# A change to a kernel

A Trainium2 kernel in raw Bass. Each change is traced through the code before it is run; then its result is given, and at the end why.

## The inputs

From the reference program:

~~~python
kernel_name = 'mk_prb_d1_jaxref_r4_b0a03f'
~~~

The reference program's inputs, by name, type and shape:

~~~text
L0_attn_x: float32 [1, 4096, 256]
L0_attn_Wq: float32 [256, 256]
L0_attn_Wk: float32 [256, 256]
L0_attn_Wv: float32 [256, 256]
L0_ffn_gate_w: float32 [8, 256]
L0_ffn_gate_b: float32 [8]
L0_ffn_w1: float32 [8, 256, 352]
L0_ffn_b1: float32 [8, 352]
L0_ffn_w3: float32 [8, 256, 352]
L0_ffn_b3: float32 [8, 352]
L0_ffn_w2: float32 [8, 352, 256]
L0_ffn_b2: float32 [8, 256]
L0_ffn_sw1: float32 [256, 352]
L0_ffn_sb1: float32 [352]
L0_ffn_sw3: float32 [256, 352]
L0_ffn_sb3: float32 [352]
L0_ffn_sw2: float32 [352, 256]
L0_ffn_sb2: float32 [256]
~~~

## The kernel

This version passes the check below. Parts that the changes do not touch are left out, as marked.

~~~python
import concourse.bass as bass
from concourse import mybir
from contextlib import ExitStack
T = 4096
D = 256
H = 16
HD = D // H
E = 8
NS = E + 1
F = 352
P = 128
EPS = 1e-5
NT = T // P
QC = 512
CH = 256
NCH = T // QC
TPC = QC // P
TPU = CH // P
DT = D // P
NJ = 2 * DT
NP_ = 2
SROW = 3 * HD
ROWS = SROW + NP_
SHIFT = 2 * HD
HALF = P // 2
ENERGY_SCALE = 1.0 / 16.0
BOUND_LIMIT = 40.0 * 16.0
SB = 3
NPB = 8
SETTLE = 10
QCH = 4
KB = 4
KTB = NT // KB
GS = 2 * NT
GH = 2 * GS
SWEEPS = 2 * H
VC = HD + 1
VW = 32
FT = [128, 128, 96]
VE = D + E
HEAD0_K = 8 * 16
HEAD_K = 4 * 16
HEAD_Q = 16 * 16
TOP = 2
ST = (TOP * T + E * (CH - 1)) // CH
SH = T // CH
UNITS = SH + ST
SA = 8
SZ = SA + ST
FIRST_VALUES = 12
FIRST_GROUPS = 2 * FIRST_VALUES + 3
UNIT_VALUES = 18
UNIT_GROUPS = 2 * UNIT_VALUES
TANH_AT = 39
JOINS = 5
SCATTERS = 3
LATE_LOADS = {0: 2, 1: 3, 3: 4, 6: 5, 11: 6, 16: 7}
BL = 32
NB_ = QC // BL
ROW_LOADS = 4
W13 = 2 * DT * F
W2C = 3 * D
GB = 3
GATHER_FROM = FIRST_GROUPS + SZ * UNIT_GROUPS + 24
GATHER_STEP = 3
X_LOADS = (0, 4, 8, 16, 24, NT)
WARM = 20
FIRST = NCH // 2
XRING = 4
PAIRS = NT // 2
SIDE_PAIR = 5
LATE_PAIR = 10
INNER = PAIRS - 2
LN_GROUPS = ((0, 4), (4, 8), (8, 12), (12, 16), (16, 24), (24, NT))
LN_LOAD = (0, 1, 2, 2, 3, 4)
def shared(u):
    return u < SA or SZ <= u < UNITS
def routed(u):
    return SA <= u < SZ
def width(u):
    return min(CH, BL * (SZ - u)) if routed(u) else CH
def part_of_tokens(u):
    return u if u < SA else u - ST
def unit_start(u):
    return FIRST_GROUPS + u * UNIT_GROUPS
def shared_loads(u):
    return sum(1 for v in range(u + 1) if shared(v) and v % 2 == u % 2)
def key_job(c):
    return 4 * c if c < FIRST else 4 * FIRST + DT * (c - FIRST)
def query_job(c):
    return 4 * c + DT if c < FIRST else 4 * FIRST + DT * c
def pair_bank(n):
    if n >= INNER:
        return 6
    if n < LATE_PAIR:
        return 0 if n < SIDE_PAIR else 4
    return 2 * ((n - LATE_PAIR) % 3)
def late_bank(m):
    return 2 + m % 3
def score_buffer(turn, g):
    return (turn * GH + g) % SB
def prob_slot(g):
    return g % NPB
def layer_program(nc, x, wqT, wkT, wvT, gT, gate_b, w1, w3, w2, b13, b2, ident, hones, prefix, ones, steps_c, out):
# ... lines 105 to 109 left out
    ALU = mybir.AluOpType
    ACT = mybir.ActivationFunctionType
    AX = mybir.AxisListType.X
    ds = bass.ds
    ctx = ExitStack()
    with ctx:
        def sb(name, shape, dt):
            return ctx.enter_context(nc.sbuf_tensor(name, shape, dt))
        def sem(name):
            return ctx.enter_context(nc.semaphore(name))
        qk_parts = nc.dram_tensor("qk_parts", (NP_, 2 * D, T), f32, kind="Internal").ap()
        qshift_parts = nc.dram_tensor("qshift_parts", (NP_, H, T), f32, kind="Internal").ap()
        xnT_rows = nc.dram_tensor("xnT_rows", (D, T), f32, kind="Internal").ap()
        slot_x = nc.dram_tensor("slot_x", (ST * CH, D), f32, kind="Internal").ap()
        slot_y = nc.dram_tensor("slot_y", (ST * CH, D), f32, kind="Internal").ap()
# ... lines 125 to 158 left out
        with ExitStack() as fallback:
            q_every = fallback.enter_context(nc.sbuf_tensor("q_every", [P, T], f32r))
            q_tile = fallback.enter_context(nc.sbuf_tensor("q_tile", [P, P], f32r))
        with ExitStack() as front:
            first_cols = front.enter_context(nc.sbuf_tensor("first_cols", [P, 3072], f32))
            wqk_lo = front.enter_context(nc.sbuf_tensor("wqk_lo", [P, 2, DT, D], f32r))
            wqk_hi = front.enter_context(nc.sbuf_tensor("wqk_hi", [P, 2, DT, D], f32r))
            wvg_lo = front.enter_context(nc.sbuf_tensor("wvg_lo", [P, DT, VE], f32r))
            wvg_hi = front.enter_context(nc.sbuf_tensor("wvg_hi", [P, DT, VE], f32r))
# ... lines 168 to 171 left out
        with ExitStack() as stage:
            x_parts = stage.enter_context(nc.sbuf_tensor("x_parts", [P, XRING * 2 * DT * QC], f32r))
            part_a = stage.enter_context(nc.sbuf_tensor("part_a", [P, 2 * NP_ * DT * QC], f32))
            x_full = stage.enter_context(nc.sbuf_tensor("x_full", [P, 2 * DT * QC], f32))
            part_q = stage.enter_context(nc.sbuf_tensor("part_q", [P, NP_ * DT * QC], f32))
# ... lines 177 to 216 left out
        PS = ctx.enter_context(nc.psum_tensor("PS", [P, 8 * QC], f32))
        def bank(b, n=1):
            return PS[:, b * QC:(b + n) * QC]
# ... lines 220 to 335 left out
        N_CONST = 4
        N_CONST2 = 6
        def stored(c):
            return (c // 2 + 1) * (16 * NP_)
        F_BANK = 6
        O_BANK = 7
        def f_half(w):
            return PS[:, F_BANK * QC + w * CH:F_BANK * QC + (w + 1) * CH]
        q_cols = qk_parts.rearrange("s p (w c i r n) -> s p w c i r n", w=2, c=QCH, i=2, r=2)
        shift_cols = qshift_parts.rearrange("s h (w c i r n) -> s h w c i r n", w=2, c=QCH, i=2, r=2)
        def load_q_rows(queue, h, sweep, landed):
            for r in range(2):
                for i in range(2):
                    dst = q_ring[r * HALF:r * HALF + ROWS, sweep, i * QC:(i + 1) * QC].bitcast(f32)
                    for s in range(2):
                        queue.dma_start(dst[s * HD:(s + 1) * HD], q_cols[s, ds(h * HD, HD), sweep, :, i, r, :]).then_inc(landed, 16)
                    queue.dma_start(dst[SHIFT + NP_:ROWS], q_cols[0, ds(h * HD, HD), sweep, :, i, r, :]).then_inc(landed, 16)
        def load_q_shift(queue, h, sweep, landed):
            for r in range(2):
                for i in range(2):
                    dst = q_ring[r * HALF + SHIFT:r * HALF + SHIFT + NP_, sweep, i * QC:(i + 1) * QC].bitcast(f32)
                    queue.dma_start(dst, shift_cols[:, ds(h, 1), sweep, :, i, r, :].rearrange("s h c n -> (s h) c n")).then_inc(landed, 16)
        def store_shift(queue, half):
            rows = slice(half * HALF, (half + 1) * HALF)
            cols = slice(half * T // 2, (half + 1) * T // 2)
            for s in range(NP_):
                queue.wait_ge(s_s1, NP_ * half + s + 1)
                queue.dma_start(qshift_parts[s, :, cols].rearrange("h (c t) -> c h t", c=FIRST), spart[rows, s, :].bitcast(f32)).then_inc(s_sst[half], 16)
        block = ctx.enter_context(nc.Block())
        @block.sync
        def _(sp):
            def load_x(i):
                lo, hi = X_LOADS[i], X_LOADS[i + 1]
                sp.dma_start(resid[:, lo:hi, :], x_v[:, lo:hi, :]).then_inc(s_x[i], 16)
# ... lines 370 to 384 left out
            def load_k_chunk(n):
                for r in range(2):
                    dst = k_stack[r * HALF:r * HALF + ROWS, n * QC:(n + 1) * QC].bitcast(f32)
                    sp.dma_start(dst[0:SHIFT],
                                 qk_parts[0, D:D + HD, n * QC:(n + 1) * QC].unsqueeze(0).to_broadcast([2, HD, QC])).then_inc(s_k[n // 2], 16)
                    sp.dma_start(dst[SHIFT + NP_:ROWS], qk_parts[1, D:D + HD, n * QC:(n + 1) * QC]).then_inc(s_k[n // 2], 16)
            def load_k_rows(h, i):
                cols = slice(i * KTB * P, (i + 1) * KTB * P)
                for r in range(2):
                    dst = k_stack[r * HALF:r * HALF + ROWS, cols].bitcast(f32)
                    sp.dma_start(dst[0:SHIFT],
                                 qk_parts[0, ds(D + h * HD, HD), cols].unsqueeze(0).to_broadcast([2, HD, KTB * P])).then_inc(s_k[i], 16)
                    sp.dma_start(dst[SHIFT + NP_:ROWS], qk_parts[1, ds(D + h * HD, HD), cols]).then_inc(s_k[i], 16)
            x_rows = xnT_rows.rearrange("(t p) n -> p t n", p=P)
            def store_keys(c):
                for s, ready in enumerate((s_hi, s_res)):
                    sp.wait_ge(ready, key_job(c) + DT)
                    sp.dma_start(store_v[s][:, DT:2 * DT, c * QC:(c + 1) * QC], key_part[c % 2][:, s, :, :].bitcast(f32)).then_inc(s_kst[c % 2], 16)
            def store_queries(c):
                for s, ready in enumerate((s_hi, s_res)):
                    sp.wait_ge(ready, query_job(c) + DT)
                    landed = s_qst[c % 2] if c < FIRST else s_qlate[c - FIRST]
                    sp.dma_start(store_v[s][:, 0:DT, c * QC:(c + 1) * QC], query_part[c][:, s, :, :].bitcast(f32)).then_inc(landed, 16)
# ... lines 408 to 454 left out
            def expert_of(u):
                if shared(u):
                    return 0
                if u == SA:
                    sp.wait_ge(s_pos, 2)
                return sp.value_load(tile_slot[0:1, u - SA:u - SA + 1], min_val=1, max_val=E)
            def load_up(u):
                sp.wait_ge(s_w13, u)
                if u >= 2:
                    sp.wait_ge(s_prod, 3 * (u - 1))
                slot = expert_of(u)
                sp.dma_start(w13_raw[:, 0, :, :], w1[ds(slot, 1), :, :].rearrange("e (t p) n -> p (e t) n", p=P)).then_inc(s_w13r, 16)
                sp.dma_start(w13_raw[:, 1, :, :], w3[ds(slot, 1), :, :].rearrange("e (t p) n -> p (e t) n", p=P)).then_inc(s_w13r, 16)
                sp.dma_start(bias_sb[:, u % 2, :], b13[ds(slot, 1), :, :].rearrange("e p n -> (e p) n")).then_inc(s_b[u % 2], 16)
            def load_down(u):
                if u == 0:
                    sp.wait_ge(s_wz, 1)
                else:
                    sp.wait_ge(s_w2, u)
                slot = expert_of(u)
                sp.dma_start(w2_raw[:, 0:2, :], w2[ds(slot, 1), 0:2 * P, :].rearrange("e (t p) n -> p (e t) n", p=P)).then_inc(s_w2r, 16)
                sp.dma_start(w2_raw[0:FT[2], 2, :], w2[ds(slot, 1), 2 * P:F, :].rearrange("e p n -> (e p) n")).then_inc(s_w2r, 16)
                sp.dma_start(w2_raw[FT[2]:FT[2] + 1, 2, :], b2[ds(slot, 1), :]).then_inc(s_w2r, 16)
            def load_slots(u):
                sp.wait_ge(s_xboth, u - 1)
                if u == SA:
                    for half in range(2):
                        sp.wait_ge(s_scat[half], 16 * TPU * TOP * SH // 2)
                rows = slot_x[(u - SA) * CH:(u - SA + 1) * CH, :].rearrange("(b r) (t g c) -> g r t b c", r=BL, t=DT, c=BL)
                for g in range(P // BL):
                    dst = slot_in[g * BL:(g + 1) * BL, u % 2, :].rearrange("p (t b c) -> p t b c", t=DT, c=BL)
                    sp.dma_start(dst, rows[g]).then_inc(s_slots[u % 2], 16)
            def next_queries(h, sweep):
                sp.wait_ge(s_scores, h * GH + (sweep + 1) * GS + sweep * SETTLE)
                load_q_rows(sp, h + 1, sweep, s_q[sweep])
                load_q_shift(sp, h + 1, sweep, s_q[sweep])
            def next_keys(h, i):
                sp.wait_ge(s_scores, h * GH + GS + 2 * KTB * (i + 1) + (SETTLE if i == KB - 1 else 0))
                load_k_rows(h + 1, i)
            def zero_rows(lo, hi):
                for i in range(lo, hi):
                    sp.wait_ge(s_scores, 10 + i)
                    sp.dma_start(slot_x[i * CH:(i + 1) * CH, :].rearrange("(p a) d -> p (a d)", p=P), zeros[:, :]).then_inc(s_zst, 16)
            loaded = [0]
            def head_loads(limit):
                while loaded[0] < 6 * (H - 1):
                    h, n = loaded[0] // 6, loaded[0] % 6
                    if h * GH + GS + (0, 16, 32, 48, 64 + SETTLE, 64 + SETTLE)[n] >= limit:
                        return
                    if n == 0:
                        next_queries(h, 0)
                    elif n < 5:
                        next_keys(h, n - 1)
                    else:
                        next_queries(h, 1)
                    loaded[0] += 1
# ... lines 511 to 527 left out
            head_loads(H * GH)
            sp.wait_ge(s_resid, SH + SWEEPS - 2)
            for c in range(QCH):
                sp.wait_ge(s_used, (c + 1) * TPC)
                sp.dma_start(out_v[:, c * TPC:(c + 1) * TPC, :], resid[:, c * TPC:(c + 1) * TPC, :]).then_inc(s_out, 16)
            for c in range(QCH, NCH):
                sp.wait_ge(s_used, (c + 1) * TPC)
                sp.wait_ge(s_yc, SZ + 2 * (c - QCH) + 2)
                sp.dma_start(out_v[:, c * TPC:(c + 1) * TPC, 0:D - HD], resid[:, c * TPC:(c + 1) * TPC, 0:D - HD]).then_inc(s_out, 16)
            sp.wait_ge(s_resid, SH + SWEEPS)
            for c in range(QCH, NCH - 2):
                sp.dma_start(out_v[:, c * TPC:(c + 1) * TPC, D - HD:D], resid[:, c * TPC:(c + 1) * TPC, D - HD:D]).then_inc(s_out, 16)
            sp.wait_ge(s_out, 16 * (NCH + QCH))
        @block.tensor
        def _(pe):
# ... lines 543 to 549 left out
            def turn_first():
                for t in range(TPC):
                    pe.wait_ge(s_first, t + 1)
                    for dt in range(DT):
                        last = pe.transpose(bank(dt)[:, t * P:(t + 1) * P], xn[:, 0, t, dt * P:(dt + 1) * P], ident_sb[:, :])
                last.then_inc(s_tr, 1)
                turned[0] += 1
            def turn_xn(c):
                pe.wait_ge(s_xn, c)
                if c:
                    pe.wait_ge(s_xt, DT * c)
                    pe.wait_ge(s_xh, DT * c)
                if paired[0]:
                    pe.wait_ge(s_vc, min(paired[0], SIDE_PAIR))
                for dt in range(DT):
                    for t in range(TPC):
                        last = pe.transpose(bank(dt)[:, t * P:(t + 1) * P], xn[:, c % 2, t, dt * P:(dt + 1) * P], ident_sb[:, :])
                last.then_inc(s_tr, 1)
                turned[0] += 1
            def first_project(w, i):
                for dt in range(DT):
                    pe.wait_ge(s_xt, dt + 1)
                    cols = xfull[:, 0, dt, :]
                    if w == 0:
                        cols = cols.rearrange("p (t j r) -> p j t r", t=TPC, j=QCH)
                    last = pe.matmul(bank(4 - 2 * w + i), wqk[:, w, dt, i * P:(i + 1) * P], cols, start=(dt == 0), stop=(dt == DT - 1))
                last.then_inc(s_qk, 1)
            def project(c, w, i, b):
                cols = slice(i * P, (i + 1) * P)
                def moving(buf, dt):
                    return buf[:, dt, :] if w else buf[:, dt, :].rearrange("p (t j r) -> p j t r", t=TPC, j=QCH)
# ... lines 581 to 589 left out
            def keys(c, i):
                if c == 1 and i == 0:
                    pe.wait_ge(s_wl, 1)
                pe.wait_ge(s_res, key_job(c - 1) + i + 1)
                project(c, 1, i, 2 + i)
            def queries(c, i):
                pe.wait_ge(s_res, query_job(c - 1) + i + 1)
                project(c, 0, i, 4 + i)
            def late_queries(c, i):
                m = (c - FIRST) * DT + i
                pe.wait_ge(s_res, key_job(NCH - 1) + m + 1 if m < DT else query_job(FIRST) + m - 2)
                if m == 2:
                    pe.wait_ge(s_vc, LATE_PAIR)
                project(c, 0, i, late_bank(m))
            def key_norms(c):
                pe.wait_ge(s_sq, key_job(c) + DT)
                own = slice(P - H - H * c, 2 * P - H - H * c)
                for dt in range(DT):
                    last = pe.matmul(bank(7), hones_b[:, dt, own], sq[:, 1, dt, :],
                                     start=(c == 0 and dt == 0), stop=(c == NCH - 1 and dt == DT - 1))
                last.then_inc(s_nk, 1)
            def query_norms(c):
                pe.wait_ge(s_sq, query_job(c) + DT)
                own = slice(P - H - H * c, 2 * P - H - H * c)
                for dt in range(DT):
                    last = pe.matmul(bank(6 if c < FIRST else 5), hones_b[:, dt, own], sq[:, 0, dt, :],
                                     start=(c % FIRST == 0 and dt == 0), stop=(c % FIRST == FIRST - 1 and dt == DT - 1))
                last.then_inc(s_nq, 1)
# ... lines 618 to 667 left out
                    query_norms(FIRST - 1)
                if c < NCH - 1:
                    turn_xn(c + 1)
                if c == FIRST:
                    value_rows(5)
                keys(c, 1)
                value_rows(c + 2)
                key_norms(c)
            late_queries(4, 0)
            late_queries(4, 1)
            pe.wait_ge(s_mk, 1)
            pe.transpose(bank(7)[0:1, 0:P], kmax[:, 0:1], ident_sb[:, :]).then_inc(s_kt, 1)
            late_queries(5, 0)
            query_norms(4)
            late_queries(5, 1)
            pe.wait_ge(s_krow, 1)
            pe.matmul(bank(7)[:, P:P + 1], krow[0:1, 0:P], ones_sb[0:1, 0:1], start=True, stop=True).then_inc(s_kb, 1)
            late_queries(6, 0)
            query_norms(5)
            late_queries(6, 1)
            late_queries(7, 0)
            query_norms(6)
            late_queries(7, 1)
            value_rows(10)
            query_norms(7)
            value_rows(11)
            pe.wait_ge(s_gcol, 1)
            pe.transpose(bank(6)[0:1, 0:P], qbound[:, 1:2], ident_sb[:, :]).then_inc(s_grow, 1)
            for n in range(12, INNER):
                value_rows(n)
            pe.wait_ge(s_kone, 2)
            pe.wait_ge(s_flag, 1)
            flag = pe.value_load(flag_i[0:1, 0:1], min_val=0, max_val=1)
            with pe.If(flag):
                pe.wait_ge(s_vc, INNER)
                pe.wait_ge(s_qzero, 1)
                with pe.Fori(0, H) as h:
                    pe.wait_ge(s_gload, h * 64 + 64)
                    pe.sem_inc(s_pass, 1)
                    with pe.Fori(0, NT) as t:
                        pe.wait_ge(s_gq, h * NT + t + 1)
                        for half in range(2):
                            for n in range(4):
                                col = (4 * half + n) * QC
                                last = pe.matmul(bank(4 * half + n), q_tile[0:ROWS, :], k_stack[0:ROWS, col:col + QC],
                                                 start=True, stop=True)
                            last.then_inc(s_gs, 1)
                        pe.wait_ge(s_gr, h * (2 * NT) + (t * 2 + 2))
                        pe.sem_inc(s_pass, 1)
                pe.wait_ge(s_loop, H * NT)
                for t in range(NT):
                    last = pe.transpose(PS[0:H, t * P:(t + 1) * P], nmax[:, t, :], ident_sb[:, :])
                last.then_inc(s_gt, 1)
                pe.wait_ge(s_shift, NCH)
                pe.wait_ge(s_again, 4 * 16)
            def scores(h, turn, g):
                sweep, i = g // GS, g % 2
                kt = g % GS // 2
                if g % GS == 0:
                    if h == 0 and sweep == 0:
                        pe.wait_ge(s_qfirst, HEAD_Q)
                    else:
                        pe.wait_ge(s_q[sweep], (h + sweep) * HEAD_Q)
                if sweep == 0 and kt % KTB == 0 and i == 0:
                    pe.wait_ge(s_k[kt // KTB], h * HEAD_K + HEAD0_K)
                for r in range(2):
                    rows = slice(r * HALF, r * HALF + ROWS)
                    last = pe.matmul(bank(2 * score_buffer(turn, g) + r), k_stack[rows, kt * P:(kt + 1) * P],
                                     q_ring[rows, sweep, i * QC:(i + 1) * QC], start=True, stop=True)
                last.then_inc(s_scores, 1)
            def values(h, sweep, kt):
                n = h * 2 + sweep
                if kt == 0 and n:
                    pe.wait_ge(s_osb, n)
                if sweep == 0 and kt % KTB == 0:
                    pe.wait_ge(s_vh, h * KB + (kt // KTB + 1))
                for j in range(QCH):
                    slot = prob_slot(sweep * GS + 2 * kt + j // 2)
                    last = pe.matmul(bank(O_BANK)[VW * j:VW * (j + 1), :], v_head[:, kt, :],
                                     probs[:, slot, (j % 2) * QC:(j % 2 + 1) * QC], start=(kt == 0), stop=(kt == NT - 1))
                if kt == NT - 1:
                    last.then_inc(s_pv, 1)
                elif sweep == 1 and kt % KTB == KTB - 1:
                    last.then_inc(s_pvb, 1)
            def up(u, j, w):
                n = 0
                for dt in range(DT):
                    for a, b in ((w13_hi, x_hi), (w13_hi, x_lo), (w13_lo, x_hi)):
                        last = pe.matmul(f_half(w)[0:FT[j], 0:width(u)], a[u % 2][:, w, dt, j * P:j * P + FT[j]],
                                         b[:, dt * CH:dt * CH + width(u)], start=(n == 0), stop=(n == 3 * DT - 1))
                        n += 1
                return last
            def down(u, t):
                n = 0
                own = min(P, width(u) - t * P)
                for j in range(3):
                    rows = FT[j] + (j == 2)
                    for a, b in ((hid_hi, w2_hi), (hid_hi, w2_lo), (hid_lo, w2_hi)):
                        last = pe.matmul(f_half(t)[0:own, :], a[0:rows, j, t * P:t * P + own], b[0:rows, j, :], start=(n == 0), stop=(n == 8))
                        n += 1
                if (t + 1) * P >= width(u):
                    last.then_inc(s_y, 1)
            def up_both(u, j):
                if u >= UNITS:
                    return
                if j == 2 and u == 0:
                    pe.wait_ge(s_prc, 1)
                if j == 0 and u > 0:
                    pe.wait_ge(s_prod, 3 * u)
                if j == 0:
                    pe.wait_ge(s_w13, u + 1)
                    pe.wait_ge(s_xboth, u + 1)
                if j == 1 or (j == 2 and u == 0):
                    pe.wait_ge(s_prod, 3 * u + j)
                if j == 2 and u > 0:
                    pe.wait_ge(s_yc, u)
                up(u, j, 0)
                up(u, j, 1).then_inc(s_ab, 1)
            def down_tile(u, t):
                if u < 0 or t * P >= width(u):
                    return
                if t == 0:
                    if u + 1 < UNITS:
                        pe.wait_ge(s_prod, 3 * u + 5)
                    pe.wait_ge(s_w2, u + 1)
                    pe.wait_ge(s_hlo, u + 1)
                down(u, t)
            issued = [0, 0, 0]
            def next_scores(count):
                for n in range(issued[0], issued[0] + count):
                    if n < SB:
                        pe.wait_ge(s_vc, INNER)
                    if n >= SB:
                        pe.wait_ge(s_exp, n - SB + 1)
                        issued[2] = max(issued[2], n - SB + 1)
                    if n < H * GH:
                        scores(n // GH, n // GH, n % GH)
                issued[0] += count
            def next_values(count):
                for m in range(issued[1], issued[1] + count):
                    if issued[2] < 2 * m + 2:
                        pe.wait_ge(s_exp, 2 * m + 2)
                        issued[2] = 2 * m + 2
                    values(m // GS, m // NT % 2, m % NT)
                issued[1] += count
            def count_choices():
                pe.wait_ge(s_prod, 2)
                pe.wait_ge(s_mask, 1)
                cm = chosen[:, :, :].rearrange("p t e -> p (t e)")
                pe.matmul(bank(F_BANK)[:, 0:NT * E], prefix_sb[:, :], cm, start=True, stop=True)
                pe.matmul(bank(F_BANK)[:, NT * E:2 * NT * E], ones_sb[:, :], cm, start=True, stop=True).then_inc(s_pre, 1)
            def unit(u):
                next_scores(2)
                up_both(u, 0)
                next_scores(2)
                next_values(2)
                next_scores(3)
                up_both(u, 1)
                next_scores(2)
                next_values(2)
                next_scores(3)
                next_values(2)
                next_scores(3)
                next_values(2)
                next_scores(3)
                if u == 0:
                    count_choices()
                down_tile(u - 1, 0)
                down_tile(u - 1, 1)
                next_scores(3)
                next_values(2)
                next_scores(3)
                next_values(2)
                next_scores(3)
                next_values(2)
                next_scores(2)
                up_both(u, 2)
                next_scores(3)
                next_values(2)
                next_scores(3)
                next_values(2)
                next_scores(1)
            next_scores(SB)
            value_rows(INNER)
            next_scores(2)
            value_rows(INNER + 1)
            next_scores(2)
            pe.wait_ge(s_vin, 2)
            next_values(1)
            for n in range(2):
                next_scores(1)
                next_values(1)
            while issued[1] < FIRST_VALUES:
                next_scores(2)
                next_values(1)
            for u in range(UNITS):
                unit(u)
            for n in range(6):
                next_scores(2)
                next_values(1)
            next_scores(2)
            down_tile(UNITS - 1, 0)
            down_tile(UNITS - 1, 1)
            next_values(1)
            while issued[1] < SWEEPS * NT:
                next_scores(2)
                next_values(1)
        @block.scalar
        def _(act):
            def root(g):
                lo, hi = LN_GROUPS[g]
                act.wait_ge(s_var, g + 1)
                nc.scalar.activation(ln_t[:, 1, lo:hi], ln_t[:, 0, lo:hi], ACT.Sqrt).then_inc(s_std, 1)
            def take_tokens(c):
                act.wait_ge(s_tr, c + 1)
                if c >= 2:
                    act.wait_ge(s_xd[c % 2], 16 * (c // 2))
                    act.wait_ge(s_xl, c - 1)
                for dt in range(DT):
                    nc.scalar.activation(xh[c % XRING][:, dt, :], bank(dt), ACT.Copy).then_inc(s_xh, 1)
                    nc.scalar.activation(xfull[:, c % 2, dt, :], bank(dt), ACT.Copy).then_inc(s_xt, 1)
            def take_first():
                act.wait_ge(s_tr, 1)
                for dt in range(DT):
                    nc.scalar.activation(xfull[:, 0, dt, :], bank(dt), ACT.Copy).then_inc(s_xt, 1)
                for dt in range(DT):
                    nc.scalar.activation(xh[0][:, dt, :], bank(dt), ACT.Copy).then_inc(s_xh, 1)
            def split_keys(c, i):
                if i == 0 and c >= 2:
                    act.wait_ge(s_kst[c % 2], stored(c - 2))
                if i == 0 and c:
                    act.wait_ge(s_nk, c)
                b = 2 + i
                act.wait_ge(s_qk, key_job(c) + i + 1)
                nc.scalar.activation(key_part[c % 2][:, 0, i, :], bank(b), ACT.Copy).then_inc(s_hi, 1)
                nc.scalar.activation(sq[:, 1, i, :], bank(b), ACT.Square).then_inc(s_sq, 1)
            def split_queries(c, i):
                if i == 0 and 2 <= c < 6:
                    act.wait_ge(s_qst[c % 2], stored(c - 2))
                if i == 0 and c == 6:
                    act.wait_ge(s_kst[1], stored(7))
                if i == 0 and c == 7:
                    act.wait_ge(s_kst[0], stored(6))
                if i == 0 and c:
                    act.wait_ge(s_nq, c)
                b = 4 + i if c < FIRST else late_bank((c - FIRST) * DT + i)
                act.wait_ge(s_qk, query_job(c) + i + 1)
                nc.scalar.activation(query_part[c][:, 0, i, :], bank(b), ACT.Copy).then_inc(s_hi, 1)
                nc.scalar.activation(sq[:, 0, i, :], bank(b), ACT.Square).then_inc(s_sq, 1)
            def keep_values(n):
                if n == 12:
                    act.wait_ge(s_qlate[0], 16 * NP_)
                act.wait_ge(s_v, n + 1)
                src = bank(pair_bank(n), 2).rearrange("p (i n) -> p i n", i=2)
                nc.scalar.activation(v_all[:, 2 * n:2 * n + 2, :], src[:, :, 0:VE], ACT.Copy).then_inc(s_vc, 1)
            root(0)
            take_first()
            root(1)
            act.wait_ge(s_const, 16 * N_CONST)
            nc.scalar.activation(wqk_hi[:, :, :, :], wqk, ACT.Copy).then_inc(s_wh, 1)
            split_keys(0, 0)
            split_keys(0, 1)
            take_tokens(1)
            split_queries(0, 0)
            split_queries(0, 1)
            root(2)
            act.wait_ge(s_const2, 16 * N_CONST2)
            nc.scalar.activation(wvg_hi[:, :, :], wvg, ACT.Copy).then_inc(s_vwh, 1)
            for c in range(1, FIRST):
                split_keys(c, 0)
                if c == 3:
                    root(4)
                split_keys(c, 1)
                if c > 1:
                    keep_values(2 * c - 3)
                split_queries(c, 0)
                take_tokens(c + 1)
                split_queries(c, 1)
                if c == 1:
                    root(3)
                keep_values(2 * c - 2)
            for c in range(FIRST, NCH):
                split_keys(c, 0)
                if c < NCH - 1:
                    take_tokens(c + 1)
                if c == FIRST:
                    keep_values(5)
                split_keys(c, 1)
                if c == FIRST:
                    root(5)
                    act.wait_ge(s_nq, FIRST)
                    nc.scalar.activation(qnorm[0:HALF, :], bank(6)[0:HALF, :], ACT.Sqrt).then_inc(s_qn, 1)
                keep_values(c + 2)
            split_queries(4, 0)
            split_queries(4, 1)
            split_queries(5, 0)
            split_queries(5, 1)
            act.wait_ge(s_kb, 1)
            nc.scalar.activation(kmax[:, 1:2], bank(7)[:, P:P + 1], ACT.Sqrt).then_inc(s_kroot, 1)
            split_queries(6, 0)
            split_queries(6, 1)
            split_queries(7, 0)
            split_queries(7, 1)
            keep_values(10)
            act.wait_ge(s_nq, NCH)
            nc.scalar.activation(qnorm[HALF:P, :], bank(5)[HALF:P, :], ACT.Sqrt).then_inc(s_qn, 1)
            nc.scalar.activation(rec[0:1, 0:1], ident_sb[0:1, 0:1], ACT.Exp)
            for n in range(11, INNER):
                keep_values(n)
            def tanh(u):
                act.wait_ge(s_prod, 3 * u + 3)
                if u:
                    act.wait_ge(s_hlo, u)
                nc.scalar.activation(hid[:, :, 0:width(u)], prod[u % 2][:, :, 0:width(u)], ACT.Tanh).then_inc(s_tanh, 1)
            for h in range(H):
                for g in range(GH):
                    if h == 0 and g == 5:
                        act.wait_ge(s_v, PAIRS)
                    if h == 0 and g == 6:
                        for half in range(2):
                            act.wait_ge(s_sst[half], 16 * NP_)
                    if h == 0 and g == 8:
                        act.wait_ge(s_lg_m, 1)
                        nc.scalar.activation(sc, bi, ACT.Exp).then_inc(s_lg_e, 1)
                    act.wait_ge(s_scores, h * GH + (g + 1))
                    nc.scalar.activation(probs[:, prob_slot(g), :], bank(2 * score_buffer(h, g), 2), ACT.Exp,
                                         scale=ENERGY_SCALE).then_inc(s_exp, 1)
                    u, place = divmod(h * GH + g - FIRST_GROUPS - TANH_AT, UNIT_GROUPS)
                    if place == 0 and 0 <= u < UNITS:
                        tanh(u)
            act.wait_ge(s_resid, SH + SWEEPS)
            for c in range(NCH - 2, NCH):
                nc.scalar.dma_start(out_v[:, c * TPC:(c + 1) * TPC, D - HD:D], resid[:, c * TPC:(c + 1) * TPC, D - HD:D]).then_inc(s_out, 16)
        @block.gpsimd
        def _(pool):
            nc.gpsimd.memset(hones_b[:, :, :], 0.0).then_inc(s_hb, 1)
            pool.wait_ge(s_xn, NCH - 1)
            nc.gpsimd.memset(v_head[:, :, :], 0.0).then_inc(s_ones, 1)
            pool.wait_ge(s_ones, 1)
            for r in range(2):
                nc.gpsimd.memset(k_stack[r * HALF + SHIFT:r * HALF + SHIFT + NP_, :].bitcast(f32), 1.0).then_inc(s_kone, 1)
                pool.wait_ge(s_kone, r + 1)
            nc.gpsimd.memset(v_head[:, :, HD:HD + 1], 1.0).then_inc(s_ones, 1)
            pool.wait_ge(s_ones, 2)
            for half in range(2):
                pool.wait_ge(s_qst[half], stored(FIRST - 2 + half))
            load_q_rows(nc.gpsimd, 0, 0, s_qfirst)
            store_shift(nc.gpsimd, 0)
            pool.wait_ge(s_sst[0], 16 * NP_)
            load_q_shift(nc.gpsimd, 0, 0, s_qfirst)
            pool.wait_ge(s_qlate[1], 16 * NP_)
            nc.gpsimd.memset(w2_raw[FT[2]:P, 2, :], 0.0).then_inc(s_wz, 1)
            pool.wait_ge(s_wz, 1)
            nc.gpsimd.memset(zeros[:, :], 0.0).then_inc(s_zero, 1)
            pool.wait_ge(s_zero, 1)
            def load_shared(u):
                if u >= 2:
                    pool.wait_ge(s_xboth, u - 1)
                nc.gpsimd.dma_start(slot_in[:, u % 2, :].rearrange("p (t n) -> p t n", t=DT),
                                    xnT_rows[:, part_of_tokens(u) * CH:(part_of_tokens(u) + 1) * CH].rearrange("(t p) n -> p t n", p=P)).then_inc(s_xin[u % 2], 16)
            def row_load(u):
                if u >= 2:
                    pool.wait_ge(s_scat[u % 2], 16 * TPU * TOP * (u // 2))
                rows = y_sb[:, u % 2, :].rearrange("p (t d) -> p t d", t=TPU)
                nc.gpsimd.dma_start(rows, x[0, u * CH:(u + 1) * CH, :].rearrange("(t p) d -> p t d", p=P)).then_inc(s_xs[u % 2], 16)
            def scatter(u):
                pool.wait_ge(s_scores, unit_start(1 + u // SCATTERS) + 4 + 10 * (u % SCATTERS))
                rows = y_sb[:, u % 2, :].rearrange("p (t d) -> p t d", t=TPU)
                pool.wait_ge(s_xs[u % 2], 16 * (u // 2 + 1))
                for t in range(TPU):
                    tile = u * TPU + t
                    last = nc.gpsimd.tensor_scalar(rows[:, t, :], rows[:, t, :], mv[:, tile, 0:1], rstd[:, tile:tile + 1],
                                                   ALU.subtract, ALU.mult)
                last.then_inc(s_xrow, 1)
                pool.wait_ge(s_xrow, u + 1)
                for t in range(TPU):
                    for k in range(TOP):
                        nc.gpsimd.indirect_dma_start(
                            out=slot_x, out_offset=bass.IndirectOffsetOnAxis(ap=pos[:, u * TPU + t, k:k + 1], axis=0),
                            in_=rows[:, t, :], in_offset=None).then_inc(s_scat[u % 2], 16)
                        if t == 0 and k == 0 and u + 1 < SH:
                            row_load(u + 1)
            def store_y(u):
                pool.wait_ge(s_yc, u + 1)
                nc.gpsimd.dma_start(slot_y[(u - SA) * CH:(u - SA + 1) * CH, :].rearrange("(t p) d -> p t d", p=P),
                                    y_sb[:, u % 2, :].rearrange("p (t d) -> p t d", t=TPU)).then_inc(s_yst[u % 2], 16)
            for half in range(2):
                pool.wait_ge(s_xd[half], 16 * FIRST)
            load_shared(0)
            load_shared(1)
            for u in range(SZ + 1):
                if u + 2 < SA or u + 2 in (SZ, SZ + 1):
                    load_shared(u + 2)
                if u == 0:
                    pool.wait_ge(s_pos, 1)
                    row_load(0)
                    pool.wait_ge(s_zst, 16 * ST)
                for v in range(SCATTERS * u, min(SCATTERS * (u + 1), SH)):
                    scatter(v)
                if routed(u - 1):
                    store_y(u - 1)
            pool.wait_ge(s_yst[0], 16 * ((ST + 1) // 2))
            pool.wait_ge(s_yst[1], 16 * (ST // 2))
            for c in range(NT):
                b = c % GB
                if c in LATE_LOADS:
# ... lines 1074 to 1082 left out
        def _(dve):
            steps = [0]
            def link(ins):
                steps[0] += 1
                ins.then_inc(s_dve, 1)
                dve.wait_ge(s_dve, steps[0])
            V = nc.vector
            V.memset(o_t[:, :, :], 0.0).then_inc(s_warm, 1)
            def variances(g):
                lo, hi = LN_GROUPS[g]
                dve.wait_ge(s_x[LN_LOAD[g]], 16)
                for t in range(lo, hi):
                    last = V.bn_stats(stats[:, t, :], resid[:, t, :])
                link(last)
                for t in range(lo, hi):
                    last = V.bn_aggr(mv[:, t, :], stats[:, t, :])
                link(last)
                V.tensor_scalar(ln_t[:, 0, lo:hi], mv[:, lo:hi, 1], EPS, None, ALU.add).then_inc(s_var, 1)
            def deviations(g):
                lo, hi = LN_GROUPS[g]
                dve.wait_ge(s_var, g + 1)
                dve.wait_ge(s_std, g + 1)
                link(V.reciprocal(rstd[:, lo:hi], ln_t[:, 1, lo:hi]))
                link(V.tensor_tensor(ln_t[:, 2, lo:hi], rstd[:, lo:hi], rstd[:, lo:hi], ALU.mult))
                link(V.tensor_tensor(ln_t[:, 2, lo:hi], ln_t[:, 2, lo:hi], ln_t[:, 0, lo:hi], ALU.mult))
                link(V.tensor_scalar(ln_t[:, 2, lo:hi], ln_t[:, 2, lo:hi], -0.5, 1.5, ALU.mult, ALU.add))
                link(V.tensor_tensor(rstd[:, lo:hi], rstd[:, lo:hi], ln_t[:, 2, lo:hi], ALU.mult))
            def normalise(c):
                if c >= 2:
                    dve.wait_ge(s_tr, c - 1)
                for t in range(TPC):
                    tile = c * TPC + t
                    last = V.tensor_scalar(xn[:, c % 2, t, :], resid[:, tile, :], mv[:, tile, 0:1], rstd[:, tile:tile + 1],
                                           ALU.subtract, ALU.mult)
                    if c == 0:
                        last.then_inc(s_first, 1)
                if c:
                    last.then_inc(s_xn, 1)
            def tokens_low(c):
                for dt in range(DT):
                    dve.wait_ge(s_xt, DT * c + dt + 1)
                    dve.wait_ge(s_xh, DT * c + dt + 1)
                    last = V.tensor_tensor(xl[c % XRING][:, dt, :], xfull[:, c % 2, dt, :], xh[c % XRING][:, dt, :].bitcast(f32), ALU.subtract)
                last.then_inc(s_xl, 1)
            def key_rest(c, i):
                dve.wait_ge(s_sq, key_job(c) + i + 1)
                buf = key_part[c % 2]
                V.tensor_tensor(buf[:, 1, i, :], bank(2 + i), buf[:, 0, i, :].bitcast(f32), ALU.subtract).then_inc(s_res, 1)
            def query_rest(c, i):
                dve.wait_ge(s_sq, query_job(c) + i + 1)
                buf = query_part[c]
                b = 4 + i if c < FIRST else late_bank((c - FIRST) * DT + i)
                V.tensor_tensor(buf[:, 1, i, :], bank(b), buf[:, 0, i, :].bitcast(f32), ALU.subtract).then_inc(s_res, 1)
# ... lines 1136 to 1197 left out
            def shift_rows(half):
                rows = slice(half * HALF, (half + 1) * HALF)
                dve.wait_ge(s_qn, half + 1)
                V.tensor_scalar(spart[rows, 0, :], qnorm[rows, :], kmax[rows, 2:3], None, ALU.mult).then_inc(s_s1, 1)
                dve.wait_ge(s_s1, NP_ * half + 1)
                V.scalar_tensor_tensor(spart[rows, 1, :], qnorm[rows, :], kmax[rows, 2:3], spart[rows, 0, :].bitcast(f32),
                                       ALU.mult, ALU.subtract).then_inc(s_s1, 1)
# ... lines 1205 to 1248 left out
            def copy_v(h, i):
                tiles = slice(i * KTB, (i + 1) * KTB)
                V.tensor_copy(v_head[:, tiles, 0:HD], v_all[:, tiles, ds(h * HD, HD)]).then_inc(s_vh, 1)
            dve.wait_ge(s_ones, 2)
            def keep_inner(n):
                dve.wait_ge(s_v, n + 1)
                src = bank(pair_bank(n), 2).rearrange("p (i n) -> p i n", i=2)
                V.tensor_copy(v_all[:, 2 * n:2 * n + 2, :], src[:, :, 0:VE]).then_inc(s_vin, 1)
# ... lines 1257 to 1265 left out
            def bc(ap):
                return ap.unsqueeze(2).to_broadcast([P, NT, E])
            def over_tokens(ap):
                return ap.unsqueeze(1).to_broadcast([P, NT, E])
# ... lines 1270 to 1301 left out
                def tiles_above(lo, dst):
                    link(V.tensor_scalar(over, cnt, -float(lo), None, ALU.add))
                    link(V.tensor_tensor(cmp_sz[:, :, :], over.unsqueeze(2).to_broadcast([P, E, E]),
                                         steps_sb[:, E:2 * E].unsqueeze(1).to_broadcast([P, E, E]), ALU.is_gt))
                    link(V.reduce_sum(dst, cmp_sz[:, :, :], axis=AX))
# ... lines 1307 to 1321 left out
            def places():
                start, rest, jump = (sizes[:, i, :] for i in (4, 7, 8))
                link(V.tensor_tensor(at, cum, ranks[:, 1, :, :], ALU.subtract))
                link(V.tensor_tensor(at, at, ranks[:, 0, :, :], ALU.add))
                link(V.tensor_tensor(t1, at, over_tokens(rest), ALU.is_ge))
                link(V.tensor_tensor(t1, t1, over_tokens(jump), ALU.mult))
                link(V.tensor_tensor(at, at, over_tokens(start), ALU.add))
                link(V.tensor_tensor(at, at, t1, ALU.add))
                for k, oh in enumerate((oh1, oh2)):
                    link(V.tensor_tensor(t1, at, oh, ALU.mult))
                    link(V.reduce_sum(posf[:, :, k], t1, axis=AX))
                V.tensor_copy(pos[:, :, :], posf[:, :, :]).then_inc(s_pos, 1)
            def experts_of_tiles():
                end, rank = (sizes[:, i, :] for i in (2, 6))
                tiles = steps_sb[0:1, 2 * E:2 * E + ST].unsqueeze(2).to_broadcast([1, ST, E])
                link(V.tensor_tensor(tile_c[:, :, :], tiles, end[0:1, :].unsqueeze(1).to_broadcast([1, ST, E]), ALU.is_ge))
                link(V.reduce_sum(tile_f[:, :], tile_c[:, :, :], axis=AX))
                link(V.scalar_tensor_tensor(tile_f[:, :], tile_c[:, :, E - 1], -float(E), tile_f[:, :], ALU.mult, ALU.add))
                link(V.tensor_tensor(tile_c[:, :, :], tiles, rank[0:1, :].unsqueeze(1).to_broadcast([1, ST, E]), ALU.is_equal))
                link(V.tensor_tensor(tile_c[:, :, :], tile_c[:, :, :],
                                     steps_sb[0:1, 2 * E:3 * E].unsqueeze(1).to_broadcast([1, ST, E]), ALU.mult))
                link(V.reduce_sum(tile_r[:, :], tile_c[:, :, :], axis=AX))
                link(V.scalar_tensor_tensor(tile_f[:, :], tile_r[:, :], 1.0, tile_f[:, :], ALU.add, ALU.add))
                V.tensor_copy(tile_slot[:, :], tile_f[:, :]).then_inc(s_pos, 1)
            changed = [0]
            def resid_written(ins):
                changed[0] += 1
                ins.then_inc(s_resid, 1)
            def take_output(n):
                dve.wait_ge(s_pv, n + 1)
                V.transpose(o_t[:, :, :].rearrange("p b d -> p (b d)"), bank(O_BANK)).then_inc(s_osb, 1)
            def add_output(n):
                h, sweep = n // 2, n % 2
                dve.wait_ge(s_osb, n + 1)
                V.reciprocal(rec[:, :], o_t[:, :, HD]).then_inc(s_loop_a, 1)
                dve.wait_ge(s_loop_a, n + 1)
                V.tensor_tensor(o_n[:, :, :], o_t[:, :, 0:HD], rec[:, :].unsqueeze(2).to_broadcast([P, NB_, HD]),
                                ALU.mult).then_inc(s_norm, 1)
                dve.wait_ge(s_norm, n + 1)
                dve.wait_ge(s_resid, changed[0])
                dst = resid[:, sweep * NT // 2:(sweep + 1) * NT // 2, h * HD:(h + 1) * HD]
                resid_written(V.tensor_tensor(dst, dst, o_n[:, :, :], ALU.add))
                assert n != SWEEPS - 2 or changed[0] == SH + SWEEPS - 2
            def next_v(h, i):
                if i < KB - 1:
                    dve.wait_ge(s_pvb, h * (KB - 1) + (i + 1))
                else:
                    dve.wait_ge(s_pv, h * 2 + 2)
                copy_v(h + 1, i)
            def gate(u, j):
                if j == 0:
                    dve.wait_ge(s_b[u % 2], (u // 2) * 16 + 16)
                dve.wait_ge(s_ab, 3 * u + j + 1)
                V.tensor_scalar(gate_in[0:FT[j], 0:width(u)], f_half(0)[0:FT[j], 0:width(u)], bias_sb[0:FT[j], u % 2, j:j + 1], 0.5,
                                ALU.add, ALU.mult).then_inc(s_gin, 1)
            def product(u, j):
                dve.wait_ge(s_gin, 3 * u + j + 1)
                V.scalar_tensor_tensor(prod[u % 2][0:FT[j], j, 0:width(u)], f_half(1)[0:FT[j], 0:width(u)], bias_sb[0:FT[j], u % 2, 3 + j:4 + j],
                                       gate_in[0:FT[j], 0:width(u)], ALU.add, ALU.mult).then_inc(s_prod, 1)
            def hidden(u):
                dve.wait_ge(s_tanh, u + 1)
                V.scalar_tensor_tensor(hid[:, :, 0:width(u)], hid[:, :, 0:width(u)], 1.0, prod[u % 2][:, :, 0:width(u)], ALU.add, ALU.mult).then_inc(s_hid, 1)
            def hidden_hi(u):
                dve.wait_ge(s_hid, u + 1)
                own = slice(0, width(u))
                V.tensor_copy(hid_hi[:, 0:2, own], hid[:, 0:2, own])
                V.tensor_copy(hid_hi[0:FT[2], 2, own], hid[0:FT[2], 2, own]).then_inc(s_hhi, 1)
            def hidden_lo(u):
                dve.wait_ge(s_hhi, u + 1)
                own = slice(0, width(u))
                V.tensor_tensor(hid_lo[:, 0:2, own], hid[:, 0:2, own], hid_hi[:, 0:2, own].bitcast(f32), ALU.subtract)
                V.tensor_tensor(hid_lo[0:FT[2], 2, own], hid[0:FT[2], 2, own], hid_hi[0:FT[2], 2, own].bitcast(f32),
                                ALU.subtract).then_inc(s_hlo, 1)
            def up_hi(u):
                dve.wait_ge(s_w13r, 32 * (u + 1))
                V.tensor_copy(w13_hi[u % 2][:, :, :, :], w13_raw[:, :, :, :]).then_inc(s_w13h, 1)
            def up_lo(u):
                dve.wait_ge(s_w13h, u + 1)
                V.tensor_tensor(w13_lo[u % 2][:, :, :, :], w13_raw[:, :, :, :], w13_hi[u % 2][:, :, :, :].bitcast(f32), ALU.subtract).then_inc(s_w13, 1)
            def down_hi(u):
                dve.wait_ge(s_w2r, 48 * (u + 1))
                V.tensor_copy(w2_hi[:, :, :], w2_raw[:, :, :]).then_inc(s_w2h, 1)
            def down_lo(u):
                dve.wait_ge(s_w2h, u + 1)
                V.tensor_tensor(w2_lo[:, :, :], w2_raw[:, :, :], w2_hi[:, :, :].bitcast(f32), ALU.subtract).then_inc(s_w2, 1)
            def turn_tokens(u):
                dve.wait_ge(s_slots[u % 2], 16 * ROW_LOADS * ((u - SA) // 2 + 1))
                V.transpose(x_t[:, :], slot_in[:, u % 2, :]).then_inc(s_tt, 1)
            def tokens_hi(u):
                if shared(u):
                    dve.wait_ge(s_xin[u % 2], 16 * shared_loads(u))
                else:
                    dve.wait_ge(s_tt, u - SA + 1)
                dve.wait_ge(s_ab, 3 * u)
                V.tensor_copy(x_hi[:, :], slot_in[:, u % 2, :] if shared(u) else x_t[:, :]).then_inc(s_xhi, 1)
            def tokens_lo(u):
                dve.wait_ge(s_xhi, u + 1)
                V.tensor_tensor(x_lo[:, :], slot_in[:, u % 2, :] if shared(u) else x_t[:, :], x_hi[:, :].bitcast(f32),
                                ALU.subtract).then_inc(s_xboth, 1)
# ... lines 1421 to 1434 left out
            def combine():
                c = joined[0]
                joined[0] += 1
                b = c % GB
                dve.wait_ge(s_got[b], (c // GB + 1) * (16 * TOP))
                dve.wait_ge(s_resid, changed[0])
                row = resid[:, c, :]
                V.scalar_tensor_tensor(row, got[b][:, 0, :], weight[:, c, 0:1], row, ALU.mult, ALU.add).then_inc(s_sum, 1)
                dve.wait_ge(s_sum, c + 1)
                V.scalar_tensor_tensor(row, got[b][:, 1, :], weight[:, c, 1:2], row, ALU.mult, ALU.add).then_inc(s_used, 1)
                dve.wait_ge(s_used, c + 1)
            def after_values(m):
                n, kt = (m - 1) // NT, (m - 1) % NT + 1
                if kt == 2 and n:
                    if n % 2 == 0:
                        next_v(n // 2 - 1, KB - 1)
                    add_output(n - 1)
                if kt == NT:
                    take_output(n)
                elif n % 2 == 1 and n < SWEEPS - 1 and kt % KTB == 0:
                    next_v(n // 2, kt // KTB - 1)
            def join(u, count):
                for n in range(count if u >= SZ + 2 else 0):
                    if joined[0] < NT:
                        combine()
# ... lines 1460 to 1521 left out
            while joined[0] < NT:
                combine()
            for m in range(FIRST_VALUES + (UNITS + 1) * UNIT_VALUES + 2, SWEEPS * NT + 2, 2):
                after_values(m)
            add_output(SWEEPS - 1)
def kernel(**inputs):
    import numpy as np
# ... lines 1529 to 1532 left out
    def columns(shared, routed):
        b = np.concatenate([shared[None], routed], 0)
        full = np.zeros((NS, 3 * P), b.dtype)
        full[:, :F] = b
        return full.reshape(NS, 3, P).transpose(0, 2, 1)
    def slots(shared, routed):
        return np.concatenate([shared[None], routed], 0)
# ... lines 1540 to 1554 left out
    aps = [nc.dram_tensor("in_" + n, v.shape, mb.dt.from_np(v.dtype), kind="ExternalInput").ap() for n, v in arrays.items()]
    out = nc.dram_tensor("out_0", (1, T, D), mb.dt.float32, kind="ExternalOutput").ap()
# ... lines 1557 to 1560 left out
~~~

## The check

Each version is built for the chip and then run in the instruction-level simulator with its race detector on. The run must end, and the outputs must be finite and agree with the reference within bounds. A version can fail by a data race, a semaphore race, a deadlock, NaN or inf, wrong values, a read of memory that it has not written, or a refusal by the build. The simulator fills memory that was never written with NaN and refuses most reads of bytes that still belong to an earlier tile. The race detector takes semaphore waits and drains, with what follows from them, as order. Queue order serves between TensorE's matmuls and transposes, except in the row-tile case below; on another engine it does not order a compute instruction's write after an earlier compute instruction's read, whatever the distance. It also counts as data races, when nothing orders them, two engines on one PSUM bank and 32-partition quadrant, reads included; two matmuls from different row tiles of one tiling mode into one bank and quadrant; and two Pool instructions in which different Q7 cores both read or both write the same 16 partitions, the cores being counted from each operand's start partition. A wait on an engine's compute instruction covers its earlier compute instructions. Most reads of SBUF or PSUM bytes last written under another tensor's name are refused, padding included.

## Change 1, to the kernel above

~~~diff
--- before.py
+++ after.py
@@ -865,9 +865,10 @@
             for n in range(6):
                 next_scores(2)
                 next_values(1)
-            next_scores(2)
+            next_scores(3)
             down_tile(UNITS - 1, 0)
             down_tile(UNITS - 1, 1)
+            next_scores(1)
             next_values(1)
             while issued[1] < SWEEPS * NT:
                 next_scores(2)
~~~

### Trace

1. The diff has one region, in the tensor engine's closing schedule.
   - `next_scores(2)` becomes `next_scores(3)` before `down_tile(UNITS - 1, 0)`. It touches the score banks (buffers `(turn * GH + g) % SB`), `k_stack`, `q_ring`, `s_scores`, and waits on `s_exp`.
   - `next_scores(1)` is added after `down_tile(UNITS - 1, 1)`, touching the same objects. No buffer, semaphore or name is new.

2. Constants: NT = 32, GS = 64, GH = 128, H = 16, so H*GH = 2048 score groups and SWEEPS*NT = 1024 values. ST = (8192 + 2040)//256 = 39, SH = 16, UNITS = 55.

3. Score counts before the edit. The start issues 3 + 2 + 2 = 7 scores and one value, then two trips bring 9 scores and 3 values. Nine trips of the `while issued[1] < FIRST_VALUES` loop bring 27 and 12, which agrees with FIRST_GROUPS = 27. One `unit` adds 18 + 11 + 7 = 36 scores and 8 + 6 + 4 = 18 values, agreeing with UNIT_GROUPS and UNIT_VALUES. After 55 units the counts are 2007 scores and 1002 values. The six-trip loop brings 2019 and 1008.

4. First hunk line: does one more score overrun the probability slots? Exp n writes slot n % 8, last read by value (n - 8)//2. With `next_scores(3)` the groups are n = 2019, 2020, 2021, so the last one needs value 1006, and values through 1007 are already queued ahead of it. `last.then_inc(s_scores, 1)` then sits behind those reads on the tensor queue, where matmuls complete in program order as the Trainium skill's tensor engine page states, and exp waits with `act.wait_ge(s_scores, h * GH + (g + 1))`. The slot reuse is ordered.

5. Second hunk line: n = 2022 needs value 1007, also queued earlier. Its own wait is `pe.wait_ge(s_exp, 2020)`, satisfiable because 2022 scores have been issued by then. Score bank 2022 % 3 was last read by exp 2019, covered by that same wait. `next_values(1)` then runs m = 1008, waiting for `s_exp` 2018. Nothing is blocked at this place.

6. Can the down tiles between them stall? `down_tile(54, ...)` waits `s_hlo` 55. Tanh 54 is placed at flat group 27 + 39 + 54*36 = 2010, before the 2022 groups issued by then. The added score is not needed for that and does not block it.

7. The remaining loop is `while issued[1] < SWEEPS * NT: next_scores(2); next_values(1)`. It starts at 1009 values, so it makes 15 trips and asks for 30 scores.
   - Before the change it starts at 2021 and ends at 2051. The last n is 2050.
   - After the change it starts at 2023 and ends at 2053. The last n is 2052.
   First trip: n = 2023, 2024, reusing slots of groups 2015 and 2016, read by values 1007 and 1008, both issued. A middle trip (eighth) issues n = 2037, 2038 with values through 1015 issued, covering groups below 2032; groups 2029 and 2030 are safe.

8. Do the surplus trips past 2047 do nothing at all? In `next_scores` only the matmuls are guarded: `if n < H * GH: scores(...)`. The wait `if n >= SB: pe.wait_ge(s_exp, n - SB + 1)` stands outside that guard. Before the change n = 2050 asks for 2048, exactly the final count. After it, trip 15 has n = 2051 and n = 2052, which ask for 2049 and 2050.

9. Who raises `s_exp`? The scalar block, printed without a gap, has `.then_inc(s_exp, 1)` once per `for h in range(H): for g in range(GH)`, hence 2048 increments. No other printed line increments it. The passing version's largest demands, 2048 in `next_scores` and 2*1023 + 2 = 2048 in `next_values`, agree with that total. Left-out lines show no further increment and none is assumed.

10. Consequence: in trip 15 the tensor queue reaches `wait_ge(s_exp, 2049)` before `values(15, 1, 31)`, m = 1023. That value alone raises `s_pv` to 32. `take_output(31)` waits `s_pv >= 32`, `add_output(31)` never follows, and `act.wait_ge(s_resid, SH + SWEEPS)` and the sync queue's equal wait stay shut. The scalar engine has already finished its 2048 exponentials, so no engine can release the tensor engine.

11. Weighing: the moved scores are ordered at their slots and banks, so no race precedes the end. The unmet wait does not depend on timing. The forecast is a hang in the last trip, with the tensor engine waiting for a 2049th exponential.

Verdict before the run: it deadlocks (chance of passing: 3 in 100).

### Result

The version deadlocked.

~~~text
DeadlockException: Deadlock detected!
simulate(): machine quiescent with 8 timeline(s) still parked — deadlock:
  The program has branches, so an instruction said to be still to come may never run.
  Core 0: PE is stuck at I-18141 (EventSemaphore, just before kernel.py:746): s_exp (Sem165) is 2048 and must be >= 2049. Everything found on this core that adds to it has run; ACT I-22638 (Activation, kernel.py:994) is the last in program order.
  Core 0: DVE is stuck at I-26735 (StreamTranspose, kernel.py:1353): s_pv (Sem167) is 31 and must be >= 32. PE I-18145 (Matmult, kernel.py:746) would add 1, but comes 4 instructions after I-18141, where PE is stuck.
  Core 0: PL is stuck at I-26757 (EventSemaphore, just after kernel.py:1080): barrier_Pool_Activation_PE_DVE_SP_gather (Sem96) is 0 and must be >= 4. SP I-26754 (Drain, just after kernel.py:539) would add 1, but comes 3 instructions after I-3378, where SP is stuck; 3 more instructions would add to it.
  Core 0: SP is stuck at I-3378 (DMACopy, kernel.py:539): s_resid (Sem183) is 47 and must be >= 48. DVE I-26742 (TensorTensor, kernel.py:1364) would add 1, but comes 4 instructions after I-26735, where DVE is stuck.
  Core 0: ACT is stuck at I-22640 (DMACopy, kernel.py:1001): s_resid (Sem183) is 47 and must be >= 48. DVE I-26742 (TensorTensor, kernel.py:1364) would add 1, but comes 4 instructions after I-26735, where DVE is stuck.
~~~

## Trying a fix

Steps 8 to 10 found this fault. PE is parked because `s_exp` is 2048 and must be >= 2049, the request of surplus index n = 2051. DVE's `s_pv` at 31 and the `s_resid` waits of SP and ACT at 47 follow from it. A repair must drop the waits that guard no score.

~~~diff
--- before.py
+++ after.py
@@ -798,5 +798,5 @@
                     if n < SB:
                         pe.wait_ge(s_vc, INNER)
-                    if n >= SB:
+                    if SB <= n < H * GH:
                         pe.wait_ge(s_exp, n - SB + 1)
                         issued[2] = max(issued[2], n - SB + 1)
~~~

The largest request left in `next_scores` is 2045, for n = 2047. The update of `issued[2]` is skipped together with the wait, so `next_values` makes its own waits for 2046 at m = 1022 and 2048 at m = 1023. Both are reachable. The new risk is tight probability slots: in trip k of the closing loop the last score needs value 1007 + k, exactly the last one queued. That still holds, so a pass is likely. Chance of passing: 95 in 100.

The patched version passed the check.

The pass confirms that every demand on `s_exp` can now be met; the patched version was not run on a chip. The patch cures the fault, keeps both moved scores and gives up no ordering that a score or value needs. The cause's "must drop the waits that guard no score" is too strong: of the five surplus waits, 2046 to 2050, only 2049 and 2050 are unreachable.

## Why change 1 failed

A wait may ask for no more increments than the kernel makes on paths that can still run; the code's own counts give this rule. Before the change the unguarded wait was harmless only because the schedule's surplus ended exactly at the last increment. A chip would hang too (not run): the Trainium skill's page on debugging hangs names unsatisfiable semaphore waits as a cause.

The trace in hindsight. Steps 8 to 10 decided it.

Step 5 is false in "waiting for `s_exp` 2018": score 2022 has already set `issued[2]` to 2020, so `if issued[2] < 2 * m + 2` skips that wait. Step 9 likewise lists 2048 among the "largest demands" of `next_values`; in the passing version the surplus index 2050 has set `issued[2]` to 2048, so no such wait is emitted for value 1023. The patched version does emit it, because its surplus indices no longer raise `issued[2]`. Neither slip touches the outcome.

Step 9 also says that left-out lines "show no further increment", which lines that are not printed cannot show; the message settles it, since "Everything found on this core that adds to it has run".

To carry over. When a change issues work earlier from a counted schedule, recount the total at the end of the closing loop and compare every wait outside the work's guard with the number of increments that exist.
